# A change to a kernel

A Trainium2 kernel in raw Bass. Each change is traced through the code before it is run; then its result is given, and at the end why.

## The inputs

The reference program's inputs, by name, type and shape:

~~~text
L0_attn_x: float32 [8, 1024, 128]
L0_attn_Wq: float32 [128, 128]
L0_attn_bq: float32 [128]
L0_attn_Wk: float32 [128, 128]
L0_attn_bk: float32 [128]
L0_attn_Wv: float32 [128, 128]
L0_attn_bv: float32 [128]
L0_attn_Wo: float32 [128, 128]
L0_attn_bo: float32 [128]
L0_ffn_Wg: float32 [8, 128]
L0_ffn_W1: float32 [8, 512, 128]
L0_ffn_b1: float32 [8, 512]
L0_ffn_Wo: float32 [128, 256]
L0_ffn_bo: float32 [128]
L1_attn_Wq: float32 [128, 128]
L1_attn_bq: float32 [128]
L1_attn_Wk: float32 [128, 128]
L1_attn_bk: float32 [128]
L1_attn_Wv: float32 [128, 128]
L1_attn_bv: float32 [128]
L1_attn_Wo: float32 [128, 128]
L1_attn_norm_w: float32 [8]
L1_ffn_shared_w1: float32 [512, 128]
L1_ffn_shared_b1: float32 [512]
L1_ffn_shared_w2: float32 [128, 512]
L1_ffn_shared_b2: float32 [128]
L1_ffn_router_w: float32 [8, 128]
L1_ffn_router_b: float32 [8]
L1_ffn_spec_w1: float32 [8, 512, 128]
L1_ffn_spec_b1: float32 [8, 512]
L1_ffn_spec_w2: float32 [8, 128, 512]
L1_ffn_spec_b2: float32 [8, 128]
~~~

## The kernel

This version passes the check below. Parts that the changes do not touch are left out, as marked.

~~~python
import itertools
from contextlib import ExitStack
import concourse.bass as bass
from concourse import mybir
from concourse.alu_op_type import AluOpType as ALU
P = 128
D = 128
SEQS, SEQ = 8, 1024
TOKENS = SEQS * SEQ
T = SEQ // P
H, DH = 16, 8
E = 8
FF = 512
ROWS = 256
UNROLL = 4
REGION = TOKENS + ROWS
ROUTED = 2 * TOKENS // ROWS + E
# ... lines 18 to 25 stand in the diff
XW = D + 2
YROWS = 2 * TOKENS
NDIFF = 5
# ... lines 29 to 31 left out
C_RANK = C_HEAD + H
C_BASE = C_RANK + E
C_EXPERT = C_BASE + E
C_COS = C_EXPERT + E
C_SIN = C_COS + T * DH
C_JOB = C_SIN + T * DH
C_TOKEN = C_JOB + ROUTED
# ... lines 39 to 45 stand in the diff
def program(nc, x_in, consts, bias_row, w_attn0, w_attn1, w_gate, w_out0, w_exp0, w_exp1, b_out0, b_out1,
            norm_w, out, xs, ys):
    fp32, bf16, i32 = mybir.dt.float32, mybir.dt.bfloat16, mybir.dt.int32
    ACT, AX = mybir.ActivationFunctionType, mybir.AxisListType
    def flat(a):
        return a.rearrange("p a d -> p (a d)")
    def at(i, n):
        return slice(i, i + n) if isinstance(i, int) else bass.DynSlice(i, n)
    with ExitStack() as ctx:
        def sb(name, shape, dt=fp32):
            return ctx.enter_context(nc.sbuf_tensor(name, shape, dt))
        def sem(name):
            return ctx.enter_context(nc.semaphore(name))
        X = sb("X", [P, SEQS * T, D])
        K = sb("K", [P, NC_COLS])
# ... lines 61 to 67 left out
        carry = [sb(f"carry{n}", [P, E]) for n in range(2)]
        table = [sb(f"table{n}", [1, ROUTED], i32) for n in range(2)]
        padrow = [sb(f"padrow{n}", [1, E], i32) for n in range(2)]
# ... lines 71 to 78 left out
        qk = sb("qk", [P, T, 2 * D])
# ... lines 80 to 82 left out
        xn2 = sb("xn2", [P, 2 * T, XW])
# ... lines 84 to 90 left out
        lr = sb("lr", [P, 8, T])
# ... lines 92 to 94 left out
        moments = sb("moments", [P, 2, 2, 2])
        stds = sb("stds", [P, 2, 2])
        bn1 = sb("bn1", [P, 2, 6])
        bn2 = sb("bn2", [P, 2, 6])
# ... lines 99 to 103 left out
        hsum = sb("hsum", [P, 4, 2 * H])
        hstd = sb("hstd", [P, 4, 2 * H])
        hrec = sb("hrec", [P, 3, 2 * H])
# ... lines 107 to 113 stand in the diff
        qT1 = sb("qT1", [P, 2, P])
        state = sb("state", [P, NDIFF, 32])
# ... lines 116 to 121 left out
        WT = [sb(f"WT{m}", [P, 2 * FF + 5]) for m in range(UNROLL)]
# ... lines 123 to 128 left out
        banks = [ctx.enter_context(nc.psum_tensor(f"bank{n}", [P, 512], fp32)) for n in range(8)]
        prods = [WT[m][:, 0:NDIFF * D].rearrange("p (d c) -> p d c", d=NDIFF) for m in range(4)]
# ... lines 131 to 136 left out
        S = {}
        def s(name):
            if name not in S:
                S[name] = sem(name)
            return S[name]
        for name in ("const_in w_in bias_in bias_split bias_rows setup_done zeroed "
                     "a0_x a0_ln1 a0_t1 a0_xT a0_qkv a0_qsub a0_v a0_exp a0_t2 a0_qT a0_kv a0_kvm "
# ... lines 144 to 150 stand in the diff
                     "a1_nat0 a1_nat1 a1_nat2 a1_nat3 "
                     "got0 got1 got2 got3 got4 got5 got6 got7 c_sum c_store").split():
            s(name)
        for n in range(2):
            for name in "table pads".split():
# ... lines 156 to 171 left out
        LAST = (JOBS[0] // UNROLL - 1, JOBS[1] // UNROLL - 1)
        LEAD = (0, AHEAD // UNROLL)
        TAIL = JOBS[1] // UNROLL - BEHIND // UNROLL
        def every_group(eng, n, run):
            run(0)
            if n == 0:
                with eng.Fori(1, LAST[0]) as i:
                    run(i)
                run(LAST[0])
            else:
                for i in range(1, LEAD[1] + 1):
                    run(i)
                with eng.Fori(LEAD[1] + 1, TAIL) as i:
                    run(i)
                for i in range(TAIL, LAST[1] + 1):
                    run(i)
# ... lines 188 to 197 left out
        def wait_earlier(eng, signal, value):
            if not isinstance(value, int) or value > 0:
                eng.wait_ge(signal, value)
        def stream(i, run):
            for r in range(T):
                def stage(lead, work, r=r):
                    seq, t = i + (r + lead) // T, (r + lead) % T
                    if 0 <= seq < SEQS:
                        work(seq, t)
# ... lines 207 to 210 left out
        def slot(i, t):
            return T * (i % 2) + t
        def need(eng, signal, i, n, each=1, more=0):
            value = each * (T * i + n) + more
            wait_earlier(eng, signal, min(value, each * TOKENS // P) if isinstance(value, int) else value)
# ... lines 216 to 225 left out
        def routing(v, i, gates, beside):
# ... lines 227 to 232 left out
            v.tensor_tensor(tmp, gates, spread(lr[:, 0, :]), ALU.subtract).then_inc(dmax, 1)
# ... lines 234 to 273 left out
            beside(11)
            v.wait_ge(pre, i + 1)
# ... lines 276 to 283 stand in the diff
            beside(12)
            v.drain()
            v.tensor_reduce(lr[:, 4, :], hot1, AX.X, ALU.add)
            v.tensor_reduce(lr[:, 5, :], hot2, AX.X, ALU.add)
            beside(13)
            v.drain()
            v.tensor_copy(idx[:, turn:turn + T, 0], lr[:, 4, :])
            v.tensor_copy(idx[:, turn:turn + T, 1], lr[:, 5, :]).then_inc(idx_ready, 1)
# ... lines 292 to 355 stand in the diff
        tiles = range(T)
        @block_.sync
        def _(sp):
            def load_x(b):
                sp.dma_start(X[:, T * b:T * (b + 1), :], x_in[b * SEQ:(b + 1) * SEQ, :]
                             .rearrange("(t p) d -> p t d", p=P)).then_inc(s("a0_x"), 16)
            sp.dma_start(qk[0:1, 0:4, :].rearrange("p a d -> p (a d)")[:, 0:NR_COLS], bias_row)\
                .then_inc(s("bias_in"), 16)
            load_x(0)
            sp.dma_start(K[:, :], consts).then_inc(s("const_in"), 16)
# ... lines 366 to 376 left out
                    .then_inc(s("bias_rows"), 16)
            for b in range(1, SEQS):
# ... lines 379 to 385 stand in the diff
                    sp.dma_start(xs[n][at(row, ROWS), :].rearrange("(a p) d -> p a d", p=P), pads[:, :, :])\
                        .then_inc(s(f"pads{n}"), 16)
                sp.dma_start(xs[n][DUMMY:DUMMY + ROWS, :].rearrange("(a p) d -> p a d", p=P), pads[:, :, :])\
                    .then_inc(s(f"pads{n}"), 16)
            def routed_in_place(n):
                sp.wait_ge(s(f"pads{n}"), 16 * (E + 1))
                for signal, count in scattered(n):
                    sp.wait_ge(signal, count * SEQS)
            def load_rows(n, i, m, row):
# ... lines 395 to 398 left out
                own = slice(1, D + 1) if natural(n, i) else slice(0, XW)
# ... lines 400 to 409 left out
            def load_routed(n):
                def load_group(i):
                    for m in range(UNROLL):
                        entry = sp.value_load(table[n][0:1, at(UNROLL * (i - LEAD[n]) + m, 1)], min_val=0,
                                              max_val=DUMMY // ROWS * E + E - 1)
                        e = entry % E
# ... lines 416 to 432 stand in the diff
                def step(r, stage):
                    def load_got(i, t):
                        need(sp, s("a1_ln1"), i, t - T + 1)
                        sp.dma_start(got[:, t, :, :].rearrange("p c d -> p (c d)"),
                                     ys[0][at(2 * (SEQ * i + P * t), 2 * P), :].rearrange("(p c) d -> p (c d)", c=2))\
                            .then_inc(s(f"got{t}"), 16)
                    def store(i, t):
                        need(sp, s("a1_ln2"), i, t + 1)
# ... lines 441 to 447 stand in the diff
            for m in range(4):
                sp.wait_ge(s(f"a1_nat{m}"), 16 * SEQS * T // 4)
            for i in range(LEAD[1]):
# ... lines 451 to 458 stand in the diff
            with sp.Fori(LEAD[1] + 1, TAIL) as i:
                load_group(i)
# ... lines 461 to 469 left out
            def store_pair(p):
                sp.wait_ge(s("c_sum"), p + 1)
                sp.dma_start(out[ROWS * p:ROWS * (p + 1), :].rearrange("(t p) d -> p t d", p=P),
                             X[:, 2 * p:2 * p + 2, :]).then_inc(s("c_store"), 16)
# ... lines 474 to 493 left out
        def _(g):
# ... lines 495 to 499 left out
            g.tensor_copy(pads[:, :, 0], K[:, C_PAD:C_PAD + ROWS // P]).then_inc(s("zeroed"), 1)
            g.drain()
            def scatter(i):
                g.wait_ge(s("a0_idx"), i + 1)
                for t in range(T * (i % 2), T * (i % 2) + T):
                    for c in range(2):
                        g.indirect_dma_start(xs[0], bass.IndirectOffsetOnAxis(idx[:, t, c:c + 1], 0),
                                             xn2[:, t, 0:XW], None).then_inc(s(f"a0_scat{i % 2}"), 16)
# ... lines 508 to 522 left out
            def body(i):
                def step(r, stage):
                    def causal(i, t):
                        need(g, s("a1_sqr"), i, t + 1)
                        all_scores = score[:, t % 2, :, :, :].rearrange("p a b c -> p (a b) c")
                        g.affine_select(out=all_scores, in_=all_scores, compare_op=ALU.is_ge, fill=0.0, base=0,
                                        pattern=[[0, H], [1, P]], channel_multiplier=-1)\
                            .then_inc(s("a1_mask"), 1)
                    def scatter_tile(i, t):
                        g.wait_ge(s("a1_idx2"), i + 1)
                        wait_earlier(g, s(f"a1_scat{t}"), 32 * i)
# ... lines 534 to 540 stand in the diff
            send_all(1)
        @block_.scalar
        def _(a):
            def experts(n):
                def act_group(i):
                    for m in range(UNROLL):
# ... lines 547 to 568 left out
            def body(i, norm, project, attend, route):
# ... lines 570 to 575 left out
                def powers(half):
                    if project:
                        own = slice(4 * half, 4 * half + 4)
                        a.activation(qk[:, own, :], qk[:, own, :], ACT.Exp).then_inc(s("a0_exp"), 1)
# ... lines 580 to 611 left out
            def body(i):
                def step(r, stage):
# ... lines 614 to 620 stand in the diff
                        need(a, s("a1_hsum"), i, t + 1)
                        a.activation(hstd[:, t % 4, :], hsum[:, t % 4, :], ACT.Sqrt, bias=eps_head[:, :],
                                     scale=1.0 / DH).then_inc(s("a1_hstd"), 1)
                    def high(i, t):
                        need(a, s("a1_rope"), i, t + 1)
                        need(a, s("a1_prod"), i, t - 1)
                        k_ = qk[:, t, D:2 * D].rearrange("p (h d) -> p h d", d=DH)
# ... lines 628 to 630 left out
                    def squares(i, t):
# ... lines 632 to 635 left out
                        last.then_inc(s("a1_sqr"), 1)
                    def copy_z(i, t):
                        need(a, s("a1_z"), i, t + 1)
                        copy(zT[:, :], banks[6][:, 0:P]).then_inc(s("a1_zT"), 1)
                    def copy_qkv(i, t):
# ... lines 641 to 643 left out
                        a.activation(sq[:, t % 2, :], banks[4][:, 0:2 * D], ACT.Square).then_inc(s("a1_qv"), 1)
                    def copy_sums(i, t):
                        if t == T - 1:
                            a.wait_ge(s("a1_sums"), i + 1)
                            copy(sums_sb[:, :], banks[4][:, 3 * D:3 * D + T * E + E]).then_inc(s("a1_scopy"), 1)
                    def features(i, t):
                        need(a, s("a1_ph"), i, t + 1)
                        a.activation(feats[t % 4][:, 1:NDIFF, :].rearrange("p a b -> p (a b)"), banks[5][:, :],
                                     ACT.Square).then_inc(s("a1_feat"), 1)
                    def copy_x1(i, t):
                        need(a, s("a1_t1"), i, t + 1)
                        copy(x1T[:, t, :], banks[2][:, 0:P]).then_inc(s("a1_xT"), 1)
                    def copy_q(i, t):
                        need(a, s("a1_plain"), i, t + 1)
                        copy(qT1[:, t % 2, :], banks[3][:, 0:P])
                        for hh in range(4):
                            a.activation(queriesT[:, hh, :], banks[3][:, 0:P], ACT.Copy,
# ... lines 661 to 677 stand in the diff
                    copy(x2T[:, :], banks[0][:, 0:P]).then_inc(s("a1_x2T"), 1)
                def copy_logits(i, t):
                    need(a, s("a1_gate"), i, t + 1)
# ... lines 681 to 687 stand in the diff
        def _(v):
            v.wait_ge(s("bias_in"), 16)
            raw = qk[0:1, 0:4, :].rearrange("p a d -> p (a d)")[:, 0:NR_COLS]
            parts = got[0:1, :, :, :].rearrange("p a c d -> p (a c d)").bitcast(bf16)
            rest = qk[0:1, 4:8, :].rearrange("p a d -> p (a d)")[:, 0:NR_COLS]
            for r in range(3):
                part = parts[:, r * NR_COLS:(r + 1) * NR_COLS]
# ... lines 695 to 703 left out
            v.memset(moments[:, :, :, :], 1.0)
            v.memset(eps_head[:, :], 2.0 ** -23)
# ... lines 706 to 712 stand in the diff
            v.tensor_copy(prefix16[:, :], K[:, C_PREFIX:C_PREFIX + P]).then_inc(s("setup_done"), 1)
            v.wait_ge(s("w_in"), 16 * 7)
            v.tensor_tensor(ropeC[:, :, :], K[:, C_COS:C_COS + T * DH].rearrange("p (t d) -> p t d", d=DH),
                            wn[:, :].unsqueeze(1).broadcast_to([P, T, DH]), ALU.mult)
            sin = K[:, C_SIN:C_SIN + T * DH].rearrange("p (t j c) -> p t j c", j=4, c=2)
# ... lines 718 to 726 left out
            def body(i, norm, project, attend, route):
# ... lines 728 to 733 left out
                def invert(half):
                    own = slice(4 * half, 4 * half + 4)
# ... lines 736 to 742 left out
                def add_attention(half):
# ... lines 744 to 746 left out
                def stats2(half):
# ... lines 748 to 756 left out
                own = slice(0 if norm else T, 2 * T if attend else T)
# ... lines 758 to 781 left out
                def early():
# ... lines 783 to 800 left out
                def beside(k):
                    if project and k in maxima:
# ... lines 803 to 807 left out
                    if norm and k == 3:
# ... lines 809 to 816 stand in the diff
                if attend:
                    v.wait_ge(s("a0_kv"), i + 1)
                    v.tensor_tensor(kvm[:, 0:D], banks[7][:, 288:288 + D], block, ALU.mult)
                    v.tensor_scalar(kvm[:, D:D + H], K[:, C_HEAD:C_HEAD + H], banks[7][:, 288 + D:288 + D + 1], None,
                                    ALU.mult).then_inc(s("a0_kvm"), 1)
                early()
# ... lines 823 to 840 left out
                if attend:
                    turn = T * (i % 2)
                    if i >= 2:
                        v.wait_ge(s(f"a0_scat{i % 2}"), 32 * T * (i // 2))
# ... lines 845 to 852 left out
            def experts(n):
# ... lines 854 to 873 left out
                def gate(i, m):
# ... lines 875 to 878 left out
                    for c in range(2):
                        last = v.scalar_tensor_tensor(HT[u][:, c, :], hp[:, c, :], WT[m][:, FF + c:FF + c + 1],
# ... lines 881 to 890 left out
                def dve_group(i):
# ... lines 892 to 914 stand in the diff
                            scale_gains()
                    if isinstance(i, int) and i == LAST[n]:
                        finish(i, UNROLL - 1)
                every_group(v, n, dve_group)
# ... lines 919 to 922 left out
            def scale_gains():
                v.wait_ge(s("a1_p"), 1)
                odds, first = gains[:, :, 1], gains[:, :, 0]
# ... lines 926 to 930 left out
            def add_routed(p):
                v.wait_ge(s(f"got{p % 8}"), 16 * (SEQS + p // 8 + 1))
                v.drain()
                for c in range(2):
                    for a_ in range(2):
                        t = 2 * p + a_
                        done = v.scalar_tensor_tensor(X[:, t, :], got_pair(p)[:, a_, c, :], gains[:, t, c:c + 1], X[:, t, :],
                                                      ALU.mult, ALU.add)
# ... lines 939 to 944 stand in the diff
                r, e1, e2 = work[:, 0], work[:, 1], work[:, 2]
                if k == 0:
                    v.scalar_tensor_tensor(e1, a_, eps, r, ALU.add, ALU.mult)
                elif k == 1:
# ... lines 949 to 951 left out
            def body(i):
                def step(r, stage):
                    layernorms = not isinstance(i, int) or 0 <= T * i + r + 6 < TOKENS // P + 9
                    def row(i, t):
                        return flat(X[:, at(T * i + t, 1), :])
                    def heads_of(a_):
                        return a_.rearrange("p (h d) -> p h d", d=DH)
                    def add_expert(c):
                        def work(i, t):
# ... lines 961 to 967 left out
                    def moments1(i, t):
                        v.bn_aggr(moments[:, t % 2, 0, :], bn1[:, t % 2, :]).then_inc(s("a1_mv"), 1)
# ... lines 970 to 976 left out
                    def normalise1(i, t):
                        v.tensor_scalar(xn[:, t, :], row(i, t), moments[:, t % 2, 0, 0:1], recs[:, 0, 0:1],
                                        ALU.subtract, ALU.mult).then_inc(s("a1_ln1"), 1)
# ... lines 980 to 991 left out
                    def turn(i, t):
                        qh = qk[:, t, :].rearrange("p (h j c) -> p h j c", j=4, c=2)
                        th = turned[:, t % 2, :].rearrange("p (h j c) -> p h j c", j=4, c=2)
                        for c in range(2):
                            v.tensor_tensor(th[:, :, :, c], qh[:, :, :, 1 - c],
                                            ropeS[:, t, :].rearrange("p (j c) -> p j c", c=2)[:, :, c]
                                            .unsqueeze(1).broadcast_to([P, 2 * H, 4]), ALU.mult)
                        v.tensor_tensor(heads_of(scaled[:, t % 2, :]), heads_of(qk[:, t, :]),
                                        ropeC[:, t, :].unsqueeze(1).broadcast_to([P, 2 * H, DH]), ALU.mult)
# ... lines 1001 to 1008 stand in the diff
                        steps = [list(step) for step in window.ap]
                        steps[1][0] = steps[3][0]
# ... lines 1011 to 1024 stand in the diff
                            need(v, s("a1_z"), i, t + 1)
                            v.tensor_tensor(state[:, :, :].rearrange("p d c -> p (d c)"),
                                            banks[7][:, 0:NDIFF * 32], K[:, C_STATE:C_STATE + NDIFF * 32],
                                            ALU.mult)\
                                .then_inc(s("a1_state"), 1)
                    def add_attention(i, t):
                        need(v, s("a1_o"), i, t + 1)
                        v.tensor_tensor(row(i, t), row(i, t), banks[6][:, P:2 * P], ALU.add)\
                            .then_inc(s("a1_x1"), 1)
# ... lines 1034 to 1060 stand in the diff
                    stage(7, moments1)
                    routes(stage, 3)
                    newton_both(2)
                    stage(3, add_turned)
                    stage(4, newton_heads(0))
# ... lines 1066 to 1080 stand in the diff
                    def work(i, t):
                        if t < T - 1:
                            return
                        own = slice(slot(i, 0), slot(i, T))
                        values, hot1, hot2, pos, tmp = (lg[:, n] for n in (0, 1, 2, 3, 4))
                        sums = sums_sb[:, :]
                        if k == 0:
                            v.wait_ge(s("a1_gcopy"), T * i + T)
# ... lines 1089 to 1115 left out
                        elif k == 15:
                            v.wait_ge(s("a1_scopy"), i + 1)
# ... lines 1118 to 1123 left out
                        elif k == 17:
                            v.tensor_reduce(lr[:, 5, :], hot1, AX.X, ALU.add)
                            v.tensor_reduce(lr[:, 6, :], hot2, AX.X, ALU.add)
                        elif k == 18:
                            v.tensor_copy(idx[:, own, 0], lr[:, 5, :])
# ... lines 1129 to 1138 stand in the diff
            def transposes(src, half, done):
                for t in range(4):
# ... lines 1141 to 1159 left out
            def experts(n):
# ... lines 1161 to 1190 left out
                def pe_group(i):
                    first, last = (isinstance(i, int) and i == at_ for at_ in (0, LAST[n]))
# ... lines 1193 to 1207 left out
            def body(i, norm, project, attend, route):
# ... lines 1209 to 1270 left out
                def flip_x2():
# ... lines 1272 to 1281 left out
                def gates():
# ... lines 1283 to 1315 left out
            def body(i):
                def step(r, stage):
                    def scores(i, t):
                        need(pe, s("a1_sqr"), i, t)
                        need(pe, s("a1_xT"), i, t + 5)
                        need(pe, s("a1_qT"), i, t + 1)
                        need(pe, s("a1_x2T"), i, t - 4)
                        for g in range(4):
                            rows = slice(32 * g, 32 * g + 32)
                            last = pe.matmul(banks[g][:, :], keysT[rows, :],
                                             queriesT[rows, :, :].rearrange("p h c -> p (h c)"),
                                             start=True, stop=True)
                        last.then_inc(s("a1_qk"), 1)
                    def mix(i, t):
                        need(pe, s("a1_x1"), i, t)
                        need(pe, s("a1_mask"), i, t + 1)
                        need(pe, s("a1_feat"), i, t + 1)
                        if t > 0:
                            wait_earlier(pe, s("a1_state"), (T - 1) * i + t)
# ... lines 1335 to 1339 left out
                        for d in range(NDIFF if t > 0 else 0):
                            for g in range(4):
                                own = slice(32 * g, 32 * g + 32)
                                last = pe.matmul(banks[6][own, 0:P], state[own, d, :], feats[t % 4][own, d, :],
                                                 start=False, stop=(d == NDIFF - 1), skip_group_check=True)
                        last.then_inc(s("a1_z"), 1)
                    def add_state(i, t):
                        if t == T - 1:
                            return
                        need(pe, s("a1_prod"), i, t + 1)
                        wait_earlier(pe, s("a1_state"), (T - 1) * i + t)
                        for d in range(NDIFF):
                            for g in range(4):
                                last = pe.matmul(banks[7][32 * g:32 * g + 32, 32 * d:32 * d + 32],
                                                 prods[t % 4][:, d, 32 * g:32 * g + 32],
# ... lines 1355 to 1364 stand in the diff
                        need(pe, s("a1_qT"), i, t + 1)
                        need(pe, s("a1_feat"), i, t)
                        for d in range(1, NDIFF):
                            last = pe.matmul(banks[5][:, P * (d - 1):P * d],
                                             K[:, C_SHIFT + P * (d - 1):C_SHIFT + P * d], qT1[:, t % 2, :],
                                             start=True, stop=True)
                        last.then_inc(s("a1_ph"), 1)
                    def project(i, t):
# ... lines 1373 to 1377 left out
                    def flip_x1(i, t):
                        need(pe, s("a1_ln1"), i, t + 1)
                        need(pe, s("a1_sqr"), i, t - 4)
                        pe.transpose(banks[2][:, 0:P], xn[:, t, :], ident).then_inc(s("a1_t1"), 1)
                    def flip_q(i, t):
                        need(pe, s("a1_rope"), i, t + 1)
# ... lines 1384 to 1403 stand in the diff
                    need(pe, s("a1_sqr"), i, t + 5)
                    pe.transpose(banks[0][:, 0:P], xn2[:, slot(i, t), 1:D + 1], ident).then_inc(s("a1_t4"), 1)
                def gates(i, t):
                    need(pe, s("a1_x2T"), i, t + 1)
                    need(pe, s("a1_zT"), i, t + 4)
# ... lines 1409 to 1412 left out
            pe.wait_ge(s("a1_scopy"), SEQS)
            experts(1)
def constants():
# ... lines 1416 to 1418 left out
    same = (p[:, None] // DH == p[None, :] // DH).astype(f)
    eye = np.eye(P, dtype=f)
# ... lines 1421 to 1428 left out
    def rows(a):
        return np.broadcast_to(np.asarray(a, f), (P, len(a)))
    parts = [eye, same, (p[:, None] < p[None, :]).astype(f), *state, *shift,
             (p[:, None] // DH == np.arange(H)[None, :]).astype(f),
             rows(E - np.arange(E)), rows(np.arange(E) * REGION),
             rows(np.arange(E)),
             np.cos(angle).reshape(P, T * DH), (np.sin(angle) * sign).reshape(P, T * DH),
# ... lines 1436 to 1442 stand in the diff
    import concourse.bacc as bacc
    from concourse.bass_utils import run_bass_kernel_spmd
    w = {k: np.asarray(v) for k, v in inputs.items()}
    cat = np.concatenate
# ... lines 1447 to 1484 left out
~~~

## The check

Each version is built for the chip and then run in the instruction-level simulator with its race detector on. The run must end, and the outputs must be finite and agree with the reference within bounds. A version can fail by a data race, a semaphore race, a deadlock, NaN or inf, wrong values, a read of memory that it has not written, or a refusal by the build. The simulator fills memory that was never written with NaN and refuses most reads of bytes that still belong to an earlier tile.

## Change 1, to the kernel above

~~~diff
--- before.py
+++ after.py
@@ -18,8 +18,6 @@
 SHARED = TOKENS // ROWS
 AHEAD = 3 * UNROLL
 BEHIND = SHARED - AHEAD
-EARLY = 24
-KNOWN = 5
 PAIRS = SHARED
 DUMMY = E * REGION
 X1_SHARED = DUMMY + ROWS
@@ -39,7 +37,8 @@
 C_PAD = C_TOKEN + TOKENS // P
 JOBS = (ROUTED, ROUTED + SHARED)
 C_OWN = C_PAD + ROWS // P
-NC_COLS = C_OWN + 4
+C_TWICE = C_OWN + 4
+NC_COLS = C_TWICE + 128
 R_QKV0, R_O0, R_QKV1, R_GATE = 0, 384, 512, 896
 NR_COLS = R_GATE + E
 EPS = 1e-5
@@ -107,7 +106,6 @@
         recs = sb("recs", [P, 3, 2])
         turned = sb("turned", [P, 2, 2 * D])
         scaled = sb("scaled", [P, 2, 2 * D])
-        ksum = sb("ksum", [P, 2, H])
         cyclic = sb("cyclic", [P, 2, H, DH + NDIFF - 1])
         keysT = sb("keysT", [P, P])
         queriesT = sb("queriesT", [P, 4, P])
@@ -144,7 +142,7 @@
                      "a0_num a0_y a0_t3 a0_yT a0_o a0_ln2 a0_t4 a0_x2T a0_gate a0_dmax "
                      "a0_p a0_mask a0_pre a0_idx a0_scat0 a0_scat1 "
                      "a1_mv a1_std a1_ln1 a1_t1 a1_xT a1_qkv a1_qv a1_hsum a1_hstd a1_rope a1_high a1_plain "
-                     "a1_qT a1_ph a1_feat a1_prod a1_qk a1_sqr a1_mask a1_z "
+                     "a1_qT a1_ph a1_feat a1_km a1_prod a1_qk a1_sqr a1_mask a1_z "
                      "a1_zT a1_st a1_state a1_o a1_x1 a1_var2 a1_ln2 a1_t4 a1_x2T a1_gate a1_gcopy "
                      "a1_p a1_mask2 a1_sums a1_scopy a1_idx2 "
                      "a1_scat0 a1_scat1 a1_scat2 a1_scat3 a1_scat4 a1_scat5 a1_scat6 a1_scat7 "
@@ -276,8 +274,6 @@
             v.tensor_tensor(pos, banks[6][:, 352:352 + T * E].rearrange("p (t e) -> p t e", e=E),
                             carry[0][:, :].unsqueeze(1).broadcast_to([P, T, E]), ALU.add)
             v.drain()
-            if i == KNOWN:
-                v.tensor_copy(snap[:, :], carry[0][:, :])
             v.tensor_tensor(carry[0][:, :], carry[0][:, :], banks[6][:, 416:416 + E], ALU.add)
             v.tensor_tensor(hot1, hot1, pos, ALU.mult)
             v.tensor_tensor(hot2, hot2, pos, ALU.mult)
@@ -292,64 +288,41 @@
             beside(14)
             v.drain()
             beside(15)
-        def table_step(v, n, part, k):
-            known = part == "early"
-            taking = n == 0
-            cnt, til, cum, gap, room = (work[:, r, :] for r in range(5))
-            whole = work[:, 5, :].bitcast(i32)
-            first, count = (0, EARLY) if known else (EARLY if taking else 0, ROUTED - (EARLY if taking else 0))
-            jobs = K[0:1, C_JOB:C_JOB + count]
-            reach, own, row = lg2[:, 0:count, :], jw[:, 0, 0:count], jw[:, 2, 0:count]
-            if k == 0:
-                v.tensor_tensor(cnt, (snap if known else carry[n])[:, :], K[:, C_BASE:C_BASE + E], ALU.subtract)
-            elif k == 1:
-                v.tensor_scalar(whole, cnt, 0.0 if known else ROWS - 1.0, None, ALU.add)
-            elif k == 2:
-                v.tensor_scalar(whole, whole, ROWS.bit_length() - 1, None, ALU.logical_shift_right)
-            elif k == 3:
-                v.tensor_copy(til, whole)
-                if not known:
-                    v.tensor_copy(padrow[n][:, :], carry[n][0:1, :])
-            elif k == 4 and taking and not known:
-                v.tensor_tensor(til, til, taken[:, 0:E], ALU.subtract)
-                v.tensor_tensor(room, taken[:, 1:E + 1], taken[:, 0:E], ALU.subtract)
-            elif k == 5:
-                v.tensor_tensor_scan(cum, ones8[:, :], til, 0.0, ALU.mult, ALU.add)
-                v.tensor_scalar(gap, til, -float(ROWS), float(REGION), ALU.mult, ALU.add)
-            elif k == 6:
-                v.tensor_tensor(reach, jobs.unsqueeze(2).broadcast_to([1, count, E]),
-                                cum[0:1, :].unsqueeze(1).broadcast_to([1, count, E]), ALU.is_ge)
-                if known:
-                    v.tensor_tensor(room, til, cum, ALU.subtract)
-                elif taking:
-                    v.scalar_tensor_tensor(gap, room, float(ROWS), gap, ALU.mult, ALU.add)
-            elif k == 7:
-                v.tensor_reduce(own, reach, AX.X, ALU.add)
-                if known:
-                    v.tensor_scalar(room, room, float(EARLY), 0.0, ALU.add, ALU.max)
-                elif taking:
-                    v.tensor_scalar(room[:, 0:1], taken[:, 0:1], float(ROWS), None, ALU.mult)
-            elif k == 8:
-                v.tensor_tensor(reach, reach, gap[0:1, :].unsqueeze(1).broadcast_to([1, count, E]), ALU.mult)
-                if known:
-                    v.tensor_tensor(taken[:, 0:E], room, til, ALU.min)
-            elif k == 9:
-                v.tensor_reduce(jw[:, 1, 0:count], reach, AX.X, ALU.add)
-                v.tensor_scalar(own, own, float(E - 1), None, ALU.min)
-            elif k == 10:
-                v.scalar_tensor_tensor(row, jobs, float(ROWS), jw[:, 1, 0:count], ALU.mult, ALU.add)
-            elif k == 11:
-                if taking and not known:
-                    v.tensor_scalar(row, row, room[0:1, 0:1], float(DUMMY), ALU.add, ALU.min)
-                else:
-                    v.tensor_scalar(row, row, float(DUMMY), None, ALU.min)
-            elif k == 12:
-                v.scalar_tensor_tensor(table[n][:, first:first + count], row, E / ROWS, own, ALU.mult, ALU.add)\
-                    .then_inc(s(f"table{n}"), 1)
+        def make_table(v, n):
+            cnt, til, cum, gap = (lr[:, k, :] for k in range(4))
+            whole = lr[:, 4, :].bitcast(i32)
+            jobs = K[0:1, C_JOB:C_JOB + ROUTED]
+            v.drain()
+            v.tensor_tensor(cnt, carry[n][:, :], K[:, C_BASE:C_BASE + E], ALU.subtract)
+            v.drain()
+            v.tensor_scalar(whole, cnt, ROWS - 1.0, None, ALU.add)
+            v.drain()
+            v.tensor_scalar(whole, whole, ROWS.bit_length() - 1, None, ALU.logical_shift_right)
+            v.drain()
+            v.tensor_copy(til, whole)
+            v.drain()
+            v.tensor_tensor_scan(cum, ones8[:, :], til, 0.0, ALU.mult, ALU.add)
+            v.tensor_scalar(gap, til, -float(ROWS), float(REGION), ALU.mult, ALU.add)
+            v.tensor_copy(padrow[n][:, :], carry[n][0:1, :])
+            v.drain()
+            v.tensor_tensor(lg2[:, :, :], jobs.unsqueeze(2).broadcast_to([1, ROUTED, E]),
+                            cum[0:1, :].unsqueeze(1).broadcast_to([1, ROUTED, E]), ALU.is_ge)
+            v.drain()
+            v.tensor_reduce(jw[:, 0, :], lg2[:, :, :], AX.X, ALU.add)
+            v.drain()
+            v.tensor_tensor(lg2[:, :, :], lg2[:, :, :], gap[0:1, :].unsqueeze(1).broadcast_to([1, ROUTED, E]),
+                            ALU.mult)
+            v.drain()
+            v.tensor_reduce(jw[:, 1, :], lg2[:, :, :], AX.X, ALU.add)
+            v.drain()
+            v.scalar_tensor_tensor(jw[:, 2, :], jobs, float(ROWS), jw[:, 1, :], ALU.mult, ALU.add)
+            v.drain()
+            v.tensor_scalar(jw[:, 2, :], jw[:, 2, :], float(DUMMY), E / ROWS, ALU.min, ALU.mult)
+            v.tensor_scalar(jw[:, 0, :], jw[:, 0, :], float(E - 1), None, ALU.min)
+            v.drain()
+            v.tensor_tensor(table[n][:, :], jw[:, 2, :], jw[:, 0, :], ALU.add).then_inc(s(f"table{n}"), 1)
+            v.drain()
         WA2 = sb("WA2", [P, 2, D])
-        work = sb("work", [P, 6, E])
-        snap = sb("snap", [P, E])
-        taken = sb("taken", [P, E + 1])
         lg2 = sb("lg2", [1, ROUTED, E])
         jw = sb("jw", [1, 3, ROUTED])
         ones8 = sb("ones8", [P, E])
@@ -379,7 +352,7 @@
                 sp.wait_ge(s("a0_x"), 16 * b)
                 load_x(b)
             def pad_routed(n):
-                sp.wait_ge(s(f"table{n}"), 2 - n)
+                sp.wait_ge(s(f"table{n}"), 1)
                 sp.wait_ge(s("zeroed"), 1)
                 for e in range(E):
                     row = sp.value_load(padrow[n][0:1, e:e + 1], min_val=0, max_val=DUMMY - ROWS)
@@ -416,17 +389,9 @@
                         load_rows(n, i, m, entry // E * ROWS)
                         load_weights(n, i, m, e)
                 return load_group
-            load_group = load_routed(0)
-            sp.wait_ge(s("table0"), 1)
-            for u in range(2):
-                sp.wait_ge(s(f"a0_scat{u}"), 32 * T * ((KNOWN + 1 - u) // 2))
-            for i in range(EARLY // UNROLL):
-                load_group(i)
-                if i == 2:
-                    pad_routed(0)
+            pad_routed(0)
             routed_in_place(0)
-            with sp.Fori(EARLY // UNROLL, LAST[0] + 1) as i:
-                load_group(i)
+            every_group(sp, 0, load_routed(0))
             for u in range(2):
                 sp.wait_ge(s(f"b0_st{u}"), 32 * (JOBS[0] // 2))
             def body(i):
@@ -441,7 +406,7 @@
                         sp.dma_start(xs[1][at(X1_SHARED + SEQ * i + P * t, P), 1:D + 1], xn2[:, slot(i, t), 1:D + 1])\
                             .then_inc(s(f"a1_nat{t % 4}"), 16)
                     stage(8, load_got)
-                    stage(-3, store)
+                    stage(-2, store)
                 stream(i, step)
             each_body(body)
             sp.wait_ge(s("setup_done"), 1)
@@ -451,8 +416,7 @@
                 for m in range(UNROLL):
                     load_rows(1, i, m, X1_SHARED + ROWS * (UNROLL * i + m))
                     load_weights(1, i, m, E)
-                if i == 1:
-                    pad_routed(1)
+            pad_routed(1)
             routed_in_place(1)
             load_group = load_routed(1)
             load_group(LEAD[1])
@@ -534,7 +498,7 @@
                         for c in range(2):
                             g.indirect_dma_start(xs[1], bass.IndirectOffsetOnAxis(idx[:, slot(i, t), c:c + 1], 0),
                                                  xn2[:, slot(i, t), 0:XW], None).then_inc(s(f"a1_scat{t}"), 16)
-                    stage(0, causal)
+                    stage(1, causal)
                     stage(-2 * T, scatter_tile)
                 stream(i, step)
             each_body(body)
@@ -614,7 +578,7 @@
                     def roots():
                         if not isinstance(i, int) or 0 <= T * i + r + 7 < TOKENS // P + 9:
                             need(a, s("a1_mv"), i, r + 8)
-                            need(a, s("a1_var2"), i, r - 1)
+                            need(a, s("a1_var2"), i, r)
                             a.activation(stds[:, (r + 1) % 2, :], moments[:, (r + 1) % 2, :, 1], ACT.Sqrt,
                                          bias=eps1[:, :]).then_inc(s("a1_std"), 1)
                     def root_heads(i, t):
@@ -661,17 +625,17 @@
                                          scale=K[:, C_OWN + hh:C_OWN + hh + 1])
                         copy(keysT[:, :], banks[3][:, P:2 * P])
                         a.activation(feats[t % 4][:, 0, :], banks[3][:, 0:P], ACT.Square).then_inc(s("a1_qT"), 1)
-                    stage(0, squares)
+                    stage(5, copy_x1)
                     stage(4, root_heads)
-                    stage(1, copy_q)
-                    stage(5, copy_x1)
-                    stage(-4, copy_x2)
-                    stage(-1, copy_z)
                     stage(2, high)
+                    stage(1, features)
+                    stage(1, squares)
+                    stage(0, copy_z)
+                    stage(2, copy_q)
                     stage(5, copy_qkv)
-                    stage(-8, copy_sums)
-                    stage(1, features)
-                    stage(-4, copy_logits)
+                    stage(-7, copy_sums)
+                    stage(-3, copy_x2)
+                    stage(-3, copy_logits)
                     roots()
                 def copy_x2(i, t):
                     need(a, s("a1_t4"), i, t + 1)
@@ -681,7 +645,7 @@
                     copy(logits[:, slot(i, t), :], banks[6][:, 2 * P:2 * P + E]).then_inc(s("a1_gcopy"), 1)
                 stream(i, step)
             each_body(body)
-            a.wait_ge(s("a1_idx2"), SEQS)
+            a.wait_ge(s("table1"), 1)
             a.activation(gains[:, :, 1], behind[:, :], ACT.Exp).then_inc(s("a1_p"), 1)
             experts(1)
         @block_.vector
@@ -706,7 +670,6 @@
             v.memset(ones16[:, :], 1.0)
             v.memset(val[:, :, D:D + 1], 1.0)
             v.memset(ones8[:, :], 1.0)
-            v.memset(taken[:, :], 0.0)
             v.wait_ge(s("const_in"), 16)
             for n in range(2):
                 v.tensor_copy(carry[n][:, :], K[:, C_BASE:C_BASE + E])
@@ -809,8 +772,6 @@
                         moments_of(0)
                     if (norm or attend) and k >= 11:
                         root(k - 11)
-                    if i == SEQS - 1:
-                        table_step(v, 0, "early", k)
                 maxima = {0: 4, 1: 5, 3: 6, 4: 7, 6: 8, 7: 9, 9: 10, 10: 11, 11: 12, 12: 13, 13: 14, 14: 15}
                 attention = {5: lambda: add_attention(0), 6: lambda: stats2(0), 8: lambda: add_attention(1),
                              9: lambda: stats2(1), 10: lambda: moments_of(T)}
@@ -892,23 +853,13 @@
                     if isinstance(i, int) and i == 0:
                         columns(0, 0)
                     for m in range(UNROLL):
-                        opening = isinstance(i, int) and i == 0
-                        def count_jobs(part):
-                            if opening:
-                                v.drain()
-                                table_step(v, n, "late", 4 * m + part)
-                                v.drain()
                         if not (isinstance(i, int) and i == LAST[n] and m == UNROLL - 1):
                             columns(*after(i, m))
-                        count_jobs(0)
                         aim(i, m)
-                        count_jobs(1)
                         if n == 0:
                             gate(i, m)
-                        count_jobs(2)
                         if not (isinstance(i, int) and i == 0 and m == 0):
                             finish(*before(i, m))
-                        count_jobs(3)
                         if n == 1 and isinstance(i, int) and i >= TAIL:
                             add_pairs(UNROLL * (i - TAIL) + m)
                         if n == 1 and isinstance(i, int) and i == 0 and m == 0:
@@ -939,6 +890,7 @@
                     if c == 0:
                         v.drain()
                 done.then_inc(s("c_sum"), 1)
+            make_table(v, 0)
             experts(0)
             v.drain()
             def newton(work, a_, eps, scale, k):
@@ -1001,8 +953,6 @@
                     def add_turned(i, t):
                         v.tensor_tensor(qk[:, t, :], scaled[:, t % 2, :], turned[:, t % 2, :], ALU.add)\
                             .then_inc(s("a1_rope"), 1)
-                    def sum_k(i, t):
-                        v.tensor_reduce(ksum[:, t % 2, :], heads_of(qk[:, t, D:2 * D]), AX.X, ALU.add)
                     def products(i, t):
                         need(v, s("a1_high"), i, t + 1)
                         window = cyclic[:, t % 2, :, 1:1 + DH].unsqueeze(1).broadcast_to([P, NDIFF - 1, H, DH])
@@ -1011,14 +961,11 @@
                         windows = bass.AP(window.tensor, window.offset, steps)
                         v.tensor_tensor(prods[t % 4][:, 1:NDIFF, :].rearrange("p d (h j) -> p d h j", j=DH),
                                         heads_of(qk[:, t, D:2 * D]).unsqueeze(1).broadcast_to([P, NDIFF - 1, H, DH]),
-                                        windows, ALU.mult).then_inc(s("a1_prod"), 1)
-                    def product0a(i, t):
-                        v.scalar_tensor_tensor(heads_of(prods[t % 4][:, 0, :]), heads_of(qk[:, t, D:2 * D]), 2.0,
-                                               ksum[:, t % 2, :].unsqueeze(2).broadcast_to([P, H, DH]),
-                                               ALU.mult, ALU.subtract)
-                    def product0b(i, t):
-                        p0 = prods[t % 4][:, 0, :]
-                        v.tensor_tensor(p0, p0, qk[:, t, D:2 * D], ALU.mult)
+                                        windows, ALU.mult)
+                    def product0(i, t):
+                        need(v, s("a1_km"), i, t + 1)
+                        v.tensor_tensor(prods[t % 4][:, 0, :], banks[6][:, 3 * P:4 * P], qk[:, t, D:2 * D], ALU.mult)\
+                            .then_inc(s("a1_prod"), 1)
                     def new_state(i, t):
                         if t < T - 1:
                             wait_earlier(v, s("a1_st"), (T - 1) * i + t + 1)
@@ -1034,27 +981,25 @@
                     def stats2(i, t):
                         v.bn_stats(bn2[:, t % 2, :], row(i, t))
                     def moments2(i, t):
-                        v.bn_aggr(moments[:, (t + 1) % 2, 1, :], bn2[:, t % 2, :]).then_inc(s("a1_var2"), 1)
+                        v.bn_aggr(moments[:, t % 2, 1, :], bn2[:, t % 2, :]).then_inc(s("a1_var2"), 1)
                     stage(3, newton_heads(2))
-                    stage(2, sum_k)
                     stage(4, sum_squares)
                     inverse()
                     routes(stage, 0)
-                    stage(-2, add_attention)
+                    stage(1, product0)
+                    stage(-1, add_attention)
                     stage(7, add_expert(0))
                     v.drain()
                     stage(7, add_expert(1))
                     newton_both(0)
                     routes(stage, 1)
-                    stage(-2, stats2)
-                    stage(2, product0a)
+                    stage(-1, stats2)
                     stage(3, scale_heads)
                     v.drain()
                     stage(7, stats1)
                     newton_both(1)
                     routes(stage, 2)
-                    stage(-2, moments2)
-                    stage(2, product0b)
+                    stage(-1, moments2)
                     stage(4, inverse_heads)
                     stage(3, turn)
                     v.drain()
@@ -1066,15 +1011,15 @@
                     v.drain()
                     routes(stage, 4)
                     stage(4, newton_heads(1))
-                    stage(-1, new_state)
+                    stage(0, new_state)
                     stage(6, normalise1)
-                    stage(-3, normalise2)
+                    stage(-2, normalise2)
                     stage(2, products)
                     v.drain()
                 def normalise2(i, t):
                     wait_earlier(v, s(f"a1_nat{t % 4}"), 16 * (2 * i + t // 4))
                     wait_earlier(v, s(f"a1_scat{t}"), 32 * (i - 1))
-                    v.tensor_scalar(xn2[:, slot(i, t), 1:D + 1], flat(X[:, at(T * i + t, 1), :]), moments[:, (t + 1) % 2, 1, 0:1],
+                    v.tensor_scalar(xn2[:, slot(i, t), 1:D + 1], flat(X[:, at(T * i + t, 1), :]), moments[:, t % 2, 1, 0:1],
                                     recs[:, 0, 1:2],
                                     ALU.subtract, ALU.mult).then_inc(s("a1_ln2"), 1)
                 def route(k):
@@ -1129,10 +1074,11 @@
                             v.tensor_copy(idx[:, own, 1], lr[:, 6, :]).then_inc(s("a1_idx2"), 1)
                     return work
                 def routes(stage, n):
-                    for first, lead in ((0, -5), (5, -6), (10, -7), (15, -9)):
+                    for first, lead in ((0, -4), (5, -5), (10, -6), (15, -8)):
                         stage(lead, route(first + n))
                 stream(i, step)
             each_body(body)
+            make_table(v, 1)
             experts(1)
         @block_.tensor
         def _(pe):
@@ -1355,10 +1301,17 @@
                                                  values_of(t)[:, g, :, :],
                                                  start=(t == 0 and d == 0), stop=True, skip_group_check=True)
                         last.then_inc(s("a1_st"), 1)
+                    def twice_keys(i, t):
+                        need(pe, s("a1_qT"), i, t + 1)
+                        need(pe, s("a1_prod"), i, t)
+                        need(pe, s("a1_zT"), i, t - 1)
+                        need(pe, s("a1_gcopy"), i, t - 4)
+                        pe.matmul(banks[6][:, 3 * P:4 * P], keysT[:, :], K[:, C_TWICE:C_TWICE + P],
+                                  start=True, stop=True).then_inc(s("a1_km"), 1)
                     def qkv(i, t):
                         need(pe, s("a1_xT"), i, t + 1)
                         need(pe, s("a1_qv"), i, t)
-                        wait_earlier(pe, s("a1_scopy"), min((T * i + t - 13) // T, SEQS))
+                        wait_earlier(pe, s("a1_scopy"), min((T * i + t - 12) // T, SEQS))
                         biased(banks[4][:, 0:3 * D], x1T[:, t, :], WA[1][:, 0:3 * D], R_QKV1, 3 * D)\
                             .then_inc(s("a1_qkv"), 1)
                     def shifts(i, t):
@@ -1384,20 +1337,21 @@
                         need(pe, s("a1_sqr"), i, t)
                         pe.transpose(banks[3][:, 0:P], qk[:, t, 0:D], ident)
                         pe.transpose(banks[3][:, P:2 * P], qk[:, t, D:2 * D], ident).then_inc(s("a1_plain"), 1)
-                    stage(-2, project)
                     stage(5, flip_x1)
-                    stage(1, flip_q)
-                    stage(-4, flip_x2)
-                    stage(-1, add_state)
-                    stage(-1, mix)
-                    stage(-8, sums)
-                    stage(5, qkv)
-                    stage(-4, gates)
+                    stage(-1, project)
+                    stage(1, twice_keys)
                     stage(1, shifts)
                     stage(1, scores)
+                    stage(0, add_state)
+                    stage(0, mix)
+                    stage(2, flip_q)
+                    stage(-7, sums)
+                    stage(5, qkv)
+                    stage(-3, flip_x2)
+                    stage(-3, gates)
                 def sums(i, t):
                     if t == T - 1:
-                        need(pe, s("a1_qv"), i, t + 13)
+                        need(pe, s("a1_qv"), i, t + 12)
                         routing_sums(banks[4], 3 * D, s("a1_mask2"), i, s("a1_sums"))
                 def flip_x2(i, t):
                     need(pe, s("a1_ln2"), i, t + 1)
@@ -1436,7 +1390,8 @@
              rows(np.arange(ROUTED)),
              2.0 * (p[:, None] + P * np.arange(TOKENS // P)),
              2.0 * (TOKENS + p[:, None] + P * np.arange(ROWS // P)),
-             (p[:, None] // DH % 4 == np.arange(4)[None, :]).astype(f)]
+             (p[:, None] // DH % 4 == np.arange(4)[None, :]).astype(f),
+             2.0 * eye - same]
     return np.ascontiguousarray(np.concatenate(parts, 1), dtype=f)
 def kernel(**inputs):
     import numpy as np
~~~

### Trace

1. Hunks in order.
- Constants: EARLY and KNOWN go; C_TWICE adds 128 columns to K.
- `ksum` goes; semaphore `a1_km` comes.
- Layer 0 loses the `snap` copy; `table_step` becomes `make_table`, with `lr`, `lg2`, `jw` as scratch; `work`, `snap`, `taken` go.
- SP: `table{n}` is awaited at 1; `pad_routed(0)` and all routed loads follow the table; `store` lead -3 to -2; `pad_routed(1)` after the lead groups.
- Pool: `causal` lead 0 to 1.
- ACT: `var2` count r-1 to r; stages reordered; gains wait on `table1`.
- DVE: setup memset, early and late table calls removed; `make_table` before each `experts`; `product0` reads bank 6 columns 384:512; attention, statistics and routing leads rise by one; `moments` index changes.
- PE: `twice_keys` writes bank 6; offsets 13 become 12; stages reordered.
- `constants()` appends `2.0 * eye - same`.

2. Is the new constant in place and the product right? The host list appends a 128-column block after the C_OWN block of 4, matching `C_TWICE = C_OWN + 4`. The matmul gives keysT.T @ (2I - same), which per token is 2k minus the head sum. `product0` multiplies by k. The removed pair computed (2k - ksum) * k, the same. Operands are SBUF stationary and moving, fp32 PSUM out, 128 columns. `product0` has one PSUM input and one SBUF input. Legal and equal.

3. Do table values hold? For job j, `cum` counts finished experts e, and row = 256j + the sum of (REGION - 256*til) over them, which is e*REGION + 256*(j - cum before e). REGION is 8448, a multiple of 256. Past the last job, own = 8 is clipped to 7 and row to DUMMY. Multiplying by E/ROWS and adding own is the old encoding. 255 is added, then the shift is by 8: the ceiling. Scratch rows `lr[:, k, :]` are [P, 8], E = T = 8. Every dependent pair is split by `v.drain()`, including the in-place `lg2` multiply. The `lr` reads by the last idx copies precede the opening drain.

4. Table counts: each `make_table` increments `table{n}` once, and SP and ACT wait for 1. `padrow` is written before that increment. Could SP deadlock? `make_table(v, 0)` precedes `experts(0)` and needs no SP load. For layer 1 SP loads groups 0 to 2, then waits on `table1`, which DVE signals before `experts(1)`, so a group waiting for consumption is released afterwards. `behind` belongs to routing, before `make_table(v, 1)` on DVE. `every_group(sp, 0, ...)` runs 0, 1 to 16, 17: 18 groups, 72 jobs. The buffer waits inside `load_rows` are left out.

5. Layer 1, general step R (global tile numbers).
PE: flip_x1(R+5), project(R-1), twice_keys(R+1), shifts(R+1), scores(R+1), add_state(R), mix(R), flip_q(R+2), sums(R-7), qkv(R+5), flip_x2(R-3), gates(R-3).
ACT: copy_x1(R+5), root_heads(R+4), high(R+2), features(R+1), squares(R+1), copy_z(R), copy_q(R+2), copy_qkv(R+5), copy_sums, copy_x2, copy_logits(R-3), roots.
DVE: sum_squares(R+4), product0(R+1), add_attention(R-1), later new_state(R), products(R+2).

6. Is bank 6 free when twice_keys(R+1) writes it? The Trainium skill makes any two engines in one bank and quadrant a collision, reads against reads included, so disjoint columns do not help.
- `need(pe, s("a1_prod"), i, t)` is R+1: product0(R) has read.
- `need(pe, s("a1_zT"), i, t - 1)` is R: copy_z(R-1) has read.
- `need(pe, s("a1_gcopy"), i, t - 4)` is R-3: copy_logits(R-4), the last gates issued, has read.
- add_attention(R-2): mix(R-1) already waited on `a1_x1` R-1.
- add_attention(R-1): project(R-1) has just run, so DVE might read while twice_keys writes. But DVE issues product0(R+1) first, and `need(v, s("a1_km"), i, t + 1)` holds it until twice_keys(R+1) is complete.
All readers are covered.

7. Do later users collide with product0(R+1)? mix(R) waits `a1_x1` R, signalled by add_attention(R-1), after product0(R+1) on the FIFO DVE. copy_z(R) needs mix(R). gates(R-3) waits `a1_zT` R+1. copy_logits(R-3) is followed, before product0(R+2), by twice_keys(R+2), whose gcopy count is R-2. Project's own waits are left out, but its lag to gates and mix is unchanged. The start flag of twice_keys falls between finished project and mix groups, so no partial sum loses its bits.

8. Operands of twice_keys: `keysT` comes from copy_q(R+1), awaited by `a1_qT` R+2, done in ACT step R-1. It is overwritten by copy_q(R+2), which waits `a1_plain` of flip_q(R+2), later on PE than twice_keys and scores. `qT1` and `queriesT` follow the same chain. First trip: at R=-1 twice_keys(0) needs only `a1_qT` 1, and the other values are not positive. Last: at R=62 it handles tile 63; at R=63 the stage is absent.

9. `prods` and `a1_prod`: products(R+2) fills rows 1 to 4 at step R, product0(R+2) fills row 0 at R+1, with a drain between and the increment on the latter. add_state(R) waits R+1. prods[(R+2)%4] was last read by add_state(R-2), long before the `a1_o` that DVE awaited. high(R+2) reuses the cyclic slot of tile R and waits `a1_prod` R+1.

10. Could the reorder close a cycle? PE flip_q(R+2) needs squares(R+1), which precedes copy_z and copy_q on ACT; rope(R+2) comes from DVE step R-1. mix(R) needs add_attention(R-1), reached after product0(R+1), whose matmul precedes mix. copy_z(R) then copy_q(R+2) match mix then flip_q. new_state(R) needs mix(R) and add_state(R), both earlier on PE. Pool causal(R) runs at Pool step R-1 after squares(R). No cycle.

11. Banks 0, 2, 3: scores(R+1) waits copy_x1(R+5) (xT R+6), copy_q(R+1), and x2T R-3, tile R-4, the last flip_x2 before it. flip_x2(R-3) waits sqr R+2 and flip_q(R+2) the same, so bank readers are finished.

12. Bank 4, the offset 12: sums for tile 8j+7 runs at R=8j+14 and waits qv 8j+19, tile R+4, the last qkv. The same step issues qkv(8j+19), whose scopy count is (8j+7)//8 = j, so it does not wait for copy_sums. Does it race? ACT places copy_qkv(R+5) before copy_sums, so the read starts after that matmul. qkv(8j+20) waits j+1. Closed.

13. LayerNorm parity: moments2 handles R-1 in slot (R+1)%2, as moments1(R+7) does; roots reads that slot and waits var2 R, the tile R-1 count. normalise2(R-2) uses slot R%2 and reciprocals of roots R-1. Routing leads move by one with copy_logits, and route -4 meets logits from -3. store(R-2) waits its own ln2.

14. Every closed check points the same way. The riskiest new access is product0's bank 6 read beside project and copy_z; it is closed by the `a1_km` wait placed ahead of add_attention, with the three twice_keys waits. What stays unseen is `load_rows` under the earlier loop start and the project waits. The forecast is a pass.

Verdict before the run: it passes the check (chance of passing: 83 in 100).

### Result

The version failed with a data race.

~~~text
PsumBankConflict: PSUM bank conflict (core 0): PE WRITE(bank6) and the earlier DVE READ(bank6) both use PSUM bank 6, partitions 0-31, and nothing orders them: the earlier instruction is DVE instruction #1461 and engine PE is only synchronized with DVE instructions through #1456.
Prior Instruction I-7511 : DVE TensorTensor wait:S[a1_km]>=2 out=[dt.float32@WT1_set:[[1029, 128], [1, 128]]] in=[dt.float32@bank6_set+384:[[512, 128], [1, 128]], dt.float32@qk_set+384:[[2048, 128], [1, 128]]] op=AluOpType.mult  update:S[a1_prod]++1
Current Instruction I-12428 :  PE Matmult wait:S[a1_feat]>=1 out=[dt.float32@bank6_set:[[512, 32], [1, 128]]] in=[dt.float32@score_set:[[4096, 128], [1, 128]], dt.float32@vpad_set:[[5120, 128], [1, 32]]] start_tensor_calc=True stop_tensor_calc=False tile_size=(128, 32) tile_position=(0, 0) 
~~~

## Trying a fix

The message's earlier instruction is `product0(1)`: DVE, `a1_km` at 2, reading bank 6 from column 384. The current one is the first matmul of `mix(0)` on PE, writing the same bank and partitions 0-31. In PE step 0, `twice_keys(1)` precedes `mix(0)`. DVE step 0 then runs `product0(1)`, which only `twice_keys(1)` releases. Later `mix(R)` is ordered behind `product0(R+1)` by `a1_x1` at R, signalled by `add_attention(R-1)`. At R = 0 that count is 0, so `need` emits no wait, and no tile -1 exists. The new `stage(1, product0)` and `stage(1, twice_keys)` set this off. `mix` must wait for `product0(R+1)` itself: `a1_prod` at R+2. `twice_keys` is too early for that wait, and waiting in `mix` also covers `copy_z(0)` and the later writers of bank 6.

~~~diff
--- before.py
+++ after.py
@@ -1274,4 +1274,5 @@
                         last.then_inc(s("a1_qk"), 1)
                     def mix(i, t):
+                        need(pe, s("a1_prod"), i, t + 2)
                         need(pe, s("a1_x1"), i, t)
                         need(pe, s("a1_mask"), i, t + 1)
~~~

`mix(0)` now waits for `a1_prod` 2, the increment of the read named in the message. Its producer needs `twice_keys(1)`, earlier on PE, so no cycle appears. For later tiles `a1_x1` already implied this order; at tile 63 `need` caps the count at 64, which `product0(63)` reaches in step 62. The next increment needs a later `twice_keys`, so it cannot race with the wait. The remaining risk is a hidden fault in left-out waits, the final drain or the table loads. Chance of passing: 80 in 100.

The patched version passed the check.

The run confirms that `mix(0)` was the unordered writer and that the other waits hold in the simulator; the patched version was not run on a chip. The patch cures the fault. It gives up the overlap of tile 0's `mix` with `product0` of tile 1, which was the conflict itself; for later tiles `a1_x1` already gave that order. The reordered stages and the table changes stay, and no second place to mend shows.

## Why change 1 failed

The rule that decides the case is on the Trainium skill's PSUM page: two engines in one bank and quadrant at the same time collide even at disjoint columns, which raises an error and mostly corrupts the read. A chip is therefore exposed whenever the two overlap; how often was not run. Before the change, product 0 came from `ksum` in SBUF, so this bank 6 read did not exist.

The trace in hindsight. Step 7 went wrong: "mix(R) waits `a1_x1` R, signalled by add_attention(R-1), after product0(R+1) on the FIFO DVE." It used the formula for a general R and never put in R = 0. Step 10 leans on the same formula in "mix(R) needs add_attention(R-1)", which is also untrue at R = 0; its finding that there is no cycle stands.

Step 8 did take the first trip, but only for `twice_keys`, whose dropped waits are harmless. The printed lines of `wait_earlier` (`value > 0`), `need` and `mix` show it: the waits of `mix(0)` left are mask 1 and feat 1, and `add_state(0)` adds only prod 1, while `product0` of tile 1 makes prod 2. The patched version asks for that 2.

Step 6's "All readers are covered" holds for the writer `twice_keys`, not for `mix` as the next writer of the bank. Step 14 named the right read but credited waits placed before it, where the conflict lies with the write that follows.

To carry over. When a change adds a PSUM access in a pipelined loop, take the next access, read or write, that another engine makes to that bank and quadrant, and evaluate the waits that order it at the first trip, where a count of 0 can drop the wait that orders every later trip.
